# A change to a kernel

A Trainium2 kernel in raw Bass. Each change is traced through the code before it is run; then its result is given, and at the end why.

## The inputs

From the reference program:

~~~python
kernel_name = 'mk_sandwich_d1_jaxref_r4_2120cc'
_drawn_inputs = setup_inputs
def setup_inputs(seed: int=0):
    np.random.seed(seed)
    _w = jnp.asarray
    def _L0_attn_setup():
        import jax, jax.numpy as jnp
        import numpy as np
        DIM = 512
        HIDDEN = 1024
        BATCH = 4
        SEQ = 512
        key = jax.random.key(seed)
        ks = jax.random.split(key, 4)
        scale_in = 1.0 / np.sqrt(DIM)
        scale_out = 1.0 / np.sqrt(HIDDEN)
        return {'x': jax.random.normal(ks[0], (BATCH, SEQ, DIM), dtype=jnp.float32), 'W_in': jax.random.normal(ks[1], (HIDDEN, DIM), dtype=jnp.float32) * scale_in, 'b_in': jnp.zeros((HIDDEN,), dtype=jnp.float32), 'W_out': jax.random.normal(ks[2], (DIM, HIDDEN), dtype=jnp.float32) * scale_out, 'b_out': jnp.zeros((DIM,), dtype=jnp.float32), 'gamma': jnp.ones((HIDDEN,), dtype=jnp.float32), 'beta': jnp.zeros((HIDDEN,), dtype=jnp.float32)}
    _L0_attn_in = _L0_attn_setup()
    def _L0_ffn_setup():
        import jax, jax.numpy as jnp
        import numpy as np
        B, S, H, I = (1, 64, 512, 1536)
        def _quantized_matmul(x, w, scale):
            wq = w.astype(jnp.float8_e4m3fn).astype(x.dtype)
            y = jnp.einsum('bsi,io->bso', x, wq)
            return y * scale
        key = jax.random.key(seed)
        ks = jax.random.split(key, 7)
        return {'x': jax.random.normal(ks[0], (B, S, H), dtype=jnp.float32), 'gate_w': jax.random.normal(ks[1], (H, I), dtype=jnp.float32) * 0.02, 'up_w': jax.random.normal(ks[2], (H, I), dtype=jnp.float32) * 0.02, 'down_w': jax.random.normal(ks[3], (I, H), dtype=jnp.float32) * 0.02, 'gate_scale': jax.random.uniform(ks[4], (I,), dtype=jnp.float32, minval=0.5, maxval=1.5), 'up_scale': jax.random.uniform(ks[5], (I,), dtype=jnp.float32, minval=0.5, maxval=1.5), 'down_scale': jax.random.uniform(ks[6], (H,), dtype=jnp.float32, minval=0.5, maxval=1.5)}
    _L0_ffn_in = _L0_ffn_setup()
    _d = {'L0_attn_x': _L0_attn_in['x'], 'L0_attn_W_in': _L0_attn_in['W_in'], 'L0_attn_b_in': _L0_attn_in['b_in'], 'L0_attn_W_out': _L0_attn_in['W_out'], 'L0_attn_b_out': _L0_attn_in['b_out'], 'L0_attn_gamma': _L0_attn_in['gamma'], 'L0_attn_beta': _L0_attn_in['beta'], 'L0_ffn_gate_w': _L0_ffn_in['gate_w'], 'L0_ffn_up_w': _L0_ffn_in['up_w'], 'L0_ffn_down_w': _L0_ffn_in['down_w'], 'L0_ffn_gate_scale': _L0_ffn_in['gate_scale'], 'L0_ffn_up_scale': _L0_ffn_in['up_scale'], 'L0_ffn_down_scale': _L0_ffn_in['down_scale']}
    _x0 = _d['L0_attn_x']
    _d['L0_attn_x'] = jax.random.normal(jax.random.fold_in(jax.random.key(seed), 1), (2, 1024, 512), dtype=_x0.dtype)
    del _x0
    return _d
def setup_inputs(seed=0):
    import zlib
    import numpy as np
    out = dict(_drawn_inputs(seed))
    spreads = {'L0_attn_b_in': (0.0, 0.1),
     'L0_attn_b_out': (0.0, 0.1),
     'L0_attn_gamma': (1.0, 0.2),
     'L0_attn_beta': (0.0, 0.1)}
    factors = {}
    for name, (base, spread) in spreads.items():
        noise = np.random.default_rng([zlib.crc32(name.encode()), seed]).standard_normal(out[name].shape)
        drawn = base * np.exp(spread * noise) if base else spread * noise
        out[name] = jnp.asarray(drawn.astype(out[name].dtype))
    for name, factor in factors.items():
        out[name] = (out[name] * factor).astype(out[name].dtype)
    return out
~~~

## The kernel

This version passes the check below. Parts that the changes do not touch are left out, as marked.

~~~python
from contextlib import ExitStack
import concourse.bass as bass
from concourse import mybir
P = 128
F32 = mybir.dt.float32
F32R = mybir.dt.float32r
I32 = mybir.dt.int32
ALU = mybir.AluOpType
ACT = mybir.ActivationFunctionType
AX_X = mybir.AxisListType.X
LN_EPS = 1e-5
EXPONENT_BITS = 0x7F800000
LEAST_NORMAL = 2.0 ** -6
ROUNDING_CONSTANT = 1.5 * 2.0 ** 20
E4M3FN_OVERFLOW = 464.0
HUGE = 1e38
class Queue:
    def __init__(self):
        self.items = {"sync": [], "tensor": [], "vector": [], "scalar": [], "gpsimd": []}
        self.added = 0
    def add(self, engine, slot, emit, rank=1):
        self.added += 1
        self.items[engine].append((slot, rank, self.added, emit))
    def free_slots(self, engine, first, end):
        used = {int(slot) for slot, rank, _, _ in self.items[engine] if rank == 1}
        return iter([slot for slot in range(first, end) if slot not in used])
    def emit(self, engine, eng, n):
        for _, _, _, emit in sorted(self.items[engine], key=lambda item: item[:3]):
            emit(eng, n)
        take_out(eng)
TAKEN = {}
def take(eng, sem, count=1):
    seen = TAKEN.get(sem.name, (0, sem))[0] + count
    TAKEN[sem.name] = (seen, sem)
    eng.wait_ge(sem, seen)
def take_out_one(eng):
    if TAKEN:
        seen, sem = TAKEN.pop(next(iter(TAKEN)))
        eng.sem_inc(sem, -seen)
def take_out(eng):
    while TAKEN:
        take_out_one(eng)
def pass_on(eng, sem):
    eng.sem_inc(sem, 1)
def recurrent_sandwich_kernel(nc, x, w_in_t, w_out_t, b_in, beta, gamma, b_out, gate_w, up_w, down_w,
# ... lines 46 to 49 left out
    KD = dim // P
    KH = hidden // P
    KI = inner // P
    T = 128
    NB = seq // T
    CH = KH * batch
    TOK = batch * T
    SLICES = 4
    TS = T // SLICES
    HALF = dim // 2
    GROUPS = batch
    TH = T // GROUPS
    QUADS = KH // 4
# ... lines 63 to 65 left out
    with ExitStack() as ctx:
        def sb(name, shape, dt=F32):
            return ctx.enter_context(nc.sbuf_tensor(name, shape, dt))
        def ps(name, shape):
            return ctx.enter_context(nc.psum_tensor(name, shape, F32))
        def sem(name):
            return ctx.enter_context(nc.semaphore(name))
# ... lines 73 to 87 left out
        OWN = 3
# ... lines 89 to 98 left out
        NP = len(pieces)
# ... lines 100 to 114 left out
        NF = 3
        sigm = sb("sigm", [P, NF, TOK])
        gated = sb("gated", [P, NF, TOK])
        fused = sb("fused", [P, NF, TOK])
# ... lines 119 to 121 left out
        RAW = OWN + 1
# ... lines 123 to 130 left out
        NG = 3
# ... lines 132 to 181 left out
        s_fused = sem("s_fused")
        s_fused_hi = sem("s_fused_hi")
        s_fused_free = sem("s_fused_free")
        s_fused_split = sem("s_fused_split")
        s_fused_split_free = sem("s_fused_split_free")
# ... lines 187 to 195 left out
                def halves(eng, n, half=half):
                    eng.bn_stats(stats[w][:, b, half, :], src[:, b, half * HALF:(half + 1) * HALF]).then_inc(
                        s_self[w], 1)
                q.add("vector", halves_at[half], halves)
            def aggregate(eng, n):
                take(eng, s_self[w], 2)
                eng.bn_aggr(mean_var[w][:, b, :], stats[w][:, b, :, :].rearrange("p h s -> p (h s)")).then_inc(
                    s_mv[w], 1)
            q.add("vector", whole_at, aggregate)
            def root(eng, n):
                take(eng, s_mv[w])
                eng.tensor_scalar(var_eps[w][:, b:b + 1], mean_var[w][:, b, 1:2], LN_EPS, 1.0, ALU.add,
                                  ALU.mult).then_inc(s_pool_self, 1)
                take(eng, s_pool_self)
                eng.tensor_tensor(rstd[w][:, b:b + 1], var_eps[w][:, b:b + 1], minus_half[:, 0:1],
                                  ALU.pow).then_inc(s_rstd[w], 1)
            q.add("gpsimd", whole_at, root)
        def ln_apply(q, slot, w, dst, src, b, done, room=None):
            for half in range(2):
                def norm(eng, n, half=half, hs=slice(half * HALF, (half + 1) * HALF)):
                    if half == 0:
                        take(eng, s_rstd[w])
                        if room is not None:
                            take(eng, room)
                    eng.tensor_scalar(dst[:, b, hs], src[:, b, hs], mean_var[w][:, b, 0:1], rstd[w][:, b:b + 1],
                                      ALU.subtract, ALU.mult).then_inc(done, 1)
                q.add("vector", slot + half, norm)
# ... lines 223 to 238 left out
            def first_vector(eng, n):
                eng.memset(warm[:, :], 0.0).then_inc(s_warm, 1)
                eng.memset(factors[:, :, :], 0.0).then_inc(s_self["setup"], 1)
                eng.memset(pairs[:, 0, :, :], 0.0).then_inc(s_self["setup"], 1)
                take(eng, s_self["setup"], 2)
                pass_on(eng, s_setup)
            q.add("vector", 0, first_vector)
            def first_pool(eng, n):
                eng.memset(minus_half[:, :], -0.5).then_inc(s_pool_self, 1)
                take(eng, s_pool_self)
                take(eng, s_setup)
            q.add("gpsimd", 0, first_pool)
            def small_vector(eng, n):
                take(eng, s_small_in, 48)
                eng.tensor_tensor(u_bias[:, :], cols[:, 0, :], cols[:, 1, :], ALU.add).then_inc(s_self["setup"], 1)
                for b in range(batch):
                    eng.tensor_copy(factors[:, b:CH:batch, 1], cols[:, 2, :]).then_inc(s_self["setup"], 1)
                take(eng, s_self["setup"], 1 + batch)
                pass_on(eng, s_scale_ready)
            q.add("vector", 3, small_vector)
            def warm_up(eng, n):
                take(eng, s_warm)
                eng.activation(warm[:, 0:1], warm[:, 1:2], ACT.Sigmoid)
                take(eng, s_scale_ready)
            q.add("scalar", 0, warm_up)
        def late_loads(q, slots):
            def rows(eng, n):
                eng.dma_start(b_out_rows[:, :], b_out.to_broadcast([P, dim])).then_inc(s_const_in, 16)
                eng.dma_start(down_scale_rows[:, :], down_scale.to_broadcast([P, dim])).then_inc(s_const_in, 16)
            q.add("sync", slots[0], rows)
            for j in range(KH):
                def load(eng, n, j=j):
                    eng.dma_start(w_out_sb[:, j, :], w_out_t[j * P:(j + 1) * P, :]).then_inc(s_w_out_in, 16)
                q.add("sync", slots[j], load)
        GATE_UP_PIECES = NP - KI
        def by_pool(i):
            return i % 4 != 3 if i < GATE_UP_PIECES else i % 3 != 2
        LAST_POOL_GATE_UP = max(i for i in range(GATE_UP_PIECES) if by_pool(i))
        assert not by_pool(GATE_UP_PIECES - 1) and not by_pool(NP - 1)
        LOAD_AHEAD = 10
# ... lines 279 to 284 left out
            def load(eng, n):
                take(eng, s_raw_free[r])
                eng.dma_start(raw[r], src).then_inc(s_raw_in[r], 16)
            room_q, room_slot = room_at.get(i - RAW, (q, 0))
            q.add("sync", max(slot - LOAD_AHEAD, room_slot if room_q is q else -LOAD_AHEAD), load)
            def binade(eng, n):
                take(eng, s_raw_in[r], 16)
                eng.tensor_scalar(rounder[r].bitcast(I32), raw[r].bitcast(I32), EXPONENT_BITS, None,
                                  ALU.bitwise_and).then_inc(s_self["pieces"], 1)
            q.add("vector", slot, binade)
            for half in range(2):
                def peak(eng, n, hs=slice(half * HALF, (half + 1) * HALF), half=half):
                    eng.tensor_reduce(peaks[:, i, half:half + 1], raw[r][:, hs], AX_X, ALU.max,
                                      apply_absolute_value=True).then_inc(s_self["pieces"], 1)
                q.add("vector", next(slots), peak)
            def constant(eng, n):
                take(eng, s_self["pieces"], 3)
                eng.tensor_scalar(rounder[r], rounder[r], LEAST_NORMAL, ROUNDING_CONSTANT, ALU.max,
                                  ALU.mult).then_inc(s_piece_ready if on_pool else s_self["rounding"], 1)
# ... lines 304 to 309 left out
                def add_constant(eng, n, part=part, cs=slice(part * size, (part + 1) * size)):
                    if part == 0:
                        take(eng, s_piece_ready if on_pool else me)
                    eng.tensor_tensor(raw[r][:, cs], raw[r][:, cs], rounder[r][:, cs], ALU.add).then_inc(me, 1)
                q.add(who, slot if on_pool else next(slots), add_constant)
            for part in range(parts):
                def take_off(eng, n, part=part, cs=slice(part * size, (part + 1) * size)):
                    if part == 0:
                        take(eng, me, parts)
                    eng.tensor_tensor(dst[:, cs], raw[r][:, cs], rounder[r][:, cs], ALU.subtract).then_inc(me, 1)
                slot = slot if on_pool else next(slots)
                q.add(who, slot, take_off)
            def report(eng, n):
                take(eng, me, parts)
                if i < NP - RAW:
                    pass_on(eng, s_raw_free[r])
                if i == LAST_POOL_GATE_UP or i >= GATE_UP_PIECES:
                    pass_on(eng, s_converted[who])
# ... lines 328 to 341 left out
                def run_step(eng, n, i=i, step=step):
                    if i:
                        take(eng, s_self["setup"])
                    step(eng).then_inc(s_self["setup"], 1)
                q.add("vector", next(slots), run_step)
            def report(eng, n):
                take(eng, s_self["setup"])
                pass_on(eng, s_guarded)
            q.add("vector", next(slots), report)
        def before(q, at, load_next, first=False):
            for b in range(batch):
                if b == 0:
                    def arrived(eng, n):
                        take(eng, s_x_in, 16 * batch if first else 16)
# ... lines 356 to 360 left out
                def load(eng, n):
                    take(eng, s_x_in_free)
                    if isinstance(n, int):
                        src = x_blocks[load_next(n)]
                    else:
                        src = x_blocks[bass.ds(load_next(n), 1)].rearrange("o t b d -> (o t) b d")
                    eng.dma_start(x_in[:, :, :], src).then_inc(s_x_in, 16)
# ... lines 368 to 370 left out
                def transposes(eng, n, b=b, bank=bank):
                    if first and b == 0:
                        take(eng, s_ident_in, 16)
                    take(eng, s_x_norm, 2)
                    take(eng, s_gate_up_free[b])
                    for k in range(KD):
                        ins = eng.transpose(bank[:, k * P:(k + 1) * P], x_in[:, b, k * P:(k + 1) * P],
                                            ident[:, :])
                    ins.then_inc(s_t1, 1)
                q.add("tensor", at["t1"][b], transposes)
                for half in range(2):
                    def copy(eng, n, b=b, bank=bank, half=half):
                        if half == 0:
                            take(eng, s_t1)
                            if b == 0 and not first:
                                take(eng, s_x_norm_t_free)
                            if b == batch - 1:
                                pass_on(eng, s_x_in_free)
                        ks = slice(half * KD // 2, (half + 1) * KD // 2)
                        ins = eng.copy(x_norm_t[:, ks, b * P:(b + 1) * P],
                                       bank[:, half * HALF:(half + 1) * HALF].rearrange("p (k t) -> p k t", t=P))
                        if half == 1:
                            ins.then_inc(s_x_norm_t, 1)
# ... lines 394 to 398 left out
                def project(eng, n, m=m, bank=bank):
                    if m == 0:
                        take(eng, s_x_norm_t, batch)
                        for b in range(batch):
                            pass_on(eng, s_gate_up_free[b])
                    take(eng, s_wide_free[bank])
                    for jj in range(2):
                        j = 2 * m + jj
                        for k in range(KD):
                            ins = eng.matmul(wide[bank][:, jj * TOK:(jj + 1) * TOK],
                                             w_in_sb[:, k, j * P:(j + 1) * P], x_norm_t[:, k, :],
                                             start=(k == 0), stop=(k == KD - 1))
                    ins.then_inc(s_u_psum, 1)
                q.add("tensor", at["u"][m], project)
                for jj in range(2):
                    def add_bias(eng, n, m=m, bank=bank, jj=jj):
                        j = 2 * m + jj
                        if jj == 0:
                            take(eng, s_u_psum)
                            if m == 0:
                                take(eng, s_u_rows_free)
                            if m == KH // 2 - 1:
                                pass_on(eng, s_x_norm_t_free)
                        chains = slice(j * batch, (j + 1) * batch)
                        ins = eng.activation(u_rows[:, chains, :].rearrange("p b t -> p (b t)"),
                                             wide[bank][:, jj * TOK:(jj + 1) * TOK], ACT.Identity,
                                             bias=u_bias[:, j:j + 1])
                        if jj == 1:
                            ins.then_inc(s_wide_free[bank] if m < KH // 2 - 1 else s_u_rows, 1)
                    q.add("scalar", at["u_copy"][m] + jj, add_bias)
            def relay_u(eng, n):
                take(eng, s_u_rows)
                pass_on(eng, s_wide_free[(KH // 2 - 1) % 2])
            q.add("gpsimd", at["pairs"], relay_u)
        def first_u(q, at, g):
            for quad in range(QUADS):
                bank = quad % 2
                def project(eng, n, quad=quad, bank=bank):
                    if quad == 0:
                        take(eng, s_x_norm_t)
                        pass_on(eng, s_gate_up_free[g])
                    take(eng, s_wide_free[bank])
                    for jj in range(4):
                        j = 4 * quad + jj
                        if g == 0 and jj % 2 == 0:
                            take(eng, s_w_in_in[j // 2], 16)
                        for k in range(KD):
                            ins = eng.matmul(wide[bank][:, jj * P:(jj + 1) * P], w_in_sb[:, k, j * P:(j + 1) * P],
                                             x_norm_t[:, k, g * P:(g + 1) * P], start=(k == 0), stop=(k == KD - 1))
                    ins.then_inc(s_u_psum, 1)
                q.add("tensor", at["u"][quad], project)
                for jj in range(4):
                    def add_bias(eng, n, quad=quad, bank=bank, jj=jj):
                        j = 4 * quad + jj
                        if jj == 0:
                            take(eng, s_u_psum)
                        ins = eng.activation(
                            pairs[:, g * TH:(g + 1) * TH, j * batch:(j + 1) * batch, 1].rearrange("p t b -> p b t"),
                            wide[bank][:, jj * P:(jj + 1) * P].rearrange("p (b t) -> p b t", b=batch),
                            ACT.Identity, bias=u_bias[:, j:j + 1])
                        if jj == 3:
                            ins.then_inc(s_scalar_self, 1)
                            take(eng, s_scalar_self)
                            pass_on(eng, s_wide_free[bank])
                            if quad == QUADS - 1:
                                eng.sem_inc(s_pairs_u, SLICES // GROUPS)
                    q.add("scalar", at["u_copy"][quad] + jj, add_bias)
        def place_u(q, slot, s):
            def place(eng, n):
                ts = slice(s * TS, (s + 1) * TS)
                ins = eng.tensor_scalar(pairs[:, ts, :, 1].rearrange("p t c -> p c t"), u_rows[:, :, ts], 0.0, 1.0,
                                          ALU.add, ALU.mult)
                if s < SLICES - 1:
                    ins.then_inc(s_pairs_u, 1)
                else:
                    ins.then_inc(s_pool_self, 1)
                    take(eng, s_pool_self)
                    pass_on(eng, s_pairs_u)
                    pass_on(eng, s_u_rows_free)
            q.add("gpsimd", slot, place)
        def recurrence(q):
            for t in range(T):
                def pre_activation(eng, n, t=t):
                    if t:
                        take(eng, s_state)
                    else:
                        take(eng, s_pairs_u)
                    eng.tensor_tensor_scan(preact[:, t % 2, :, :].rearrange("p c k -> p (c k)"),
                                           factors[:, :, :].rearrange("p c k -> p (c k)"),
                                           pairs[:, t, :, :].rearrange("p c k -> p (c k)"), 0.0, ALU.mult,
                                           ALU.add).then_inc(s_preact, 1)
                    if t and t % TS == 0:
                        pass_on(eng, s_slice_done)
                    if t + 1 < T and (t + 1) % TS == 0:
                        take(eng, s_pairs_u)
                    take_out_one(eng)
                q.add("vector", t, pre_activation, rank=-2)
                def state(eng, n, t=t):
                    if t == 0:
                        take(eng, s_slice_copied)
                    take(eng, s_preact)
                    eng.activation(pairs[:, (t + 1) % T, :, 0], preact[:, t % 2, :, 1], ACT.Tanh).then_inc(s_state, 1)
                    if t + 1 < T and (t + 1) % TS == 0:
                        take(eng, s_slice_copied)
                    take_out_one(eng)
                q.add("scalar", t, state, rank=-1)
            def end_vector(eng, n):
                take(eng, s_state)
                pass_on(eng, s_slice_done)
            q.add("vector", T, end_vector, rank=2)
        def copy_states(q, slot, s, tell=False, by_time=False):
            def collect(eng, n):
                take(eng, s_slice_done)
                if s == 0:
                    take(eng, s_states_free)
                def rows(begin, end):
                    if not by_time:
                        return states[:, :, begin:end]
                    g = begin // TH
                    return states_by_time[:, :, g, :, begin - g * TH:end - g * TH]
                def of_pairs(begin, end):
                    if not by_time:
                        return pairs[:, begin:end, :, 0].rearrange("p t c -> p c t")
                    return pairs[:, begin:end, :, 0].rearrange("p t (j b) -> p j b t", b=batch)
                first, last = s * TS + 1, (s + 1) * TS + 1
                end = min(last, T)
                ins = eng.tensor_scalar(rows(first - 1, end - 1), of_pairs(first, end), 0.0, 1.0, ALU.add, ALU.mult)
                if last > T:
                    ins = eng.tensor_scalar(rows(T - 1, T), of_pairs(0, 1), 0.0, 1.0, ALU.add, ALU.mult)
                if tell:
                    ins.then_inc(s_pool_self, 1)
                    take(eng, s_pool_self)
                    pass_on(eng, s_states)
                    pass_on(eng, s_slice_copied)
                else:
                    ins.then_inc(s_slice_copied, 1)
            q.add("gpsimd", slot, collect)
        LAG = 3
        GATE_UP_SLOTS = 3.75
        DOWN_SLOTS = 1.87
        def down_chunk(q, i, slot, first=False):
            f = i % NF
            def products(eng, n):
                take(eng, s_fused_split)
                if first:
                    take(eng, s_converted["gpsimd" if by_pool(GATE_UP_PIECES + i) else "vector"])
                for b in range(batch):
                    if i == 0:
                        take(eng, s_wide_free[2 + b])
                    for part in (fused_hi, fused_lo):
                        ins = eng.matmul(wide[2 + b][:, :], part[:, f, b * P:(b + 1) * P], down_q[:, i, :],
                                         start=(i == 0 and part is fused_hi),
                                         stop=(i == KI - 1 and part is fused_lo))
                    if i == KI - 1:
                        ins.then_inc(s_z_psum, 1)
                if i < KI - 1:
                    ins.then_inc(s_fused_split_free, 1)
            q.add("tensor", slot, products)
        def gate_up_products(q, i, slot, first=False, by_time=False):
            g = i % NG
            def products(eng, n):
                if i == 0:
                    take(eng, s_x1_split, batch)
                    for b in range(batch):
                        pass_on(eng, s_wide_free[b if by_time else 2 + b])
                    if first:
                        take(eng, s_guarded)
                        take(eng, s_converted["gpsimd"])
                take(eng, s_gate_up_free[g])
                for v, w_q in enumerate((gate_q, up_q)):
                    for k in range(KD):
                        for part in (x1_hi, x1_lo):
                            ins = eng.matmul(gate_up[g][:, v, :], w_q[:, k, i * P:(i + 1) * P], part[:, k, :],
                                             start=(k == 0 and part is x1_hi),
                                             stop=(k == KD - 1 and part is x1_lo))
                ins.then_inc(s_gate_up, 1)
            q.add("tensor", slot, products)
        def gate_up_use(q, i, sigmoid_at, silu_at, up_at, high_at):
            g = i % NG
            f = i % NF
            def sigmoid(eng, n):
                take(eng, s_gate_up)
                if i == KI - 1:
                    pass_on(eng, s_x1_split_free)
                eng.activation(sigm[:, f, :], gate_up[g][:, 0, :], ACT.Sigmoid,
                               scale=gate_scale_cols[:, i:i + 1]).then_inc(s_sigm, 1)
            q.add("scalar", sigmoid_at, sigmoid)
            def silu(eng, n):
                take(eng, s_sigm)
                eng.scalar_tensor_tensor(out=gated[:, f, :], in0=gate_up[g][:, 0, :],
                                         scalar=gate_scale_cols[:, i:i + 1], in1=sigm[:, f, :], op0=ALU.mult,
                                         op1=ALU.mult).then_inc(s_self["fused"], 1)
            q.add("vector", silu_at, silu)
            def times_up(eng, n):
                take(eng, s_self["fused"])
                take(eng, s_fused_free)
                eng.scalar_tensor_tensor(out=fused[:, f, :], in0=gate_up[g][:, 1, :],
                                         scalar=up_scale_sb[:, i:i + 1], in1=gated[:, f, :], op0=ALU.mult,
                                         op1=ALU.mult).then_inc(s_fused, 1)
            q.add("vector", up_at, times_up)
            def high(eng, n):
                take(eng, s_fused)
                pass_on(eng, s_gate_up_free[g])
                take(eng, s_fused_split_free)
                eng.copy(fused_hi[:, f, :], fused[:, f, :]).then_inc(s_fused_hi, 1)
            q.add("scalar", high_at, high)
            def low(eng, n):
                take(eng, s_fused_hi)
                eng.tensor_tensor(fused_lo[:, f, :], fused[:, f, :], fused_hi[:, f, :].bitcast(F32),
                                  ALU.subtract).then_inc(s_pool_self, 1)
                take(eng, s_pool_self)
                pass_on(eng, s_fused_free)
                pass_on(eng, s_fused_split)
            q.add("gpsimd", high_at, low)
        CHUNKS_IN_TIME = KI - 1
        DOWN_IN_TIME = CHUNKS_IN_TIME - LAG
        def ffn_chunks(q, at, begin, end, used, first=False, by_time=False, beside=True):
            for i in range(begin, end):
                slot = at + GATE_UP_SLOTS * (i - begin) + DOWN_SLOTS * max(0, i - max(begin, LAG))
                gate_up_products(q, i, slot, first, by_time)
                if i >= LAG:
                    down_chunk(q, i - LAG, slot + GATE_UP_SLOTS, first)
                if i < used:
                    if beside:
                        c = int(slot + 4.7)
                        gate_up_use(q, i, c, c + 2, c + 3, c + (5 if i < LAG else 4))
                    else:
                        c = slot + GATE_UP_SLOTS
                        gate_up_use(q, i, c, c + 1.2, c + 1.4, c + 2.4)
            if end == KI:
                for i in range(KI - LAG, KI):
                    down_chunk(q, i, slot + 6)
        def ffn_rest(q, at):
            gate_up_products(q, KI - 1, -2)
            gate_up_use(q, KI - 2, *at["next_to_last"])
            gate_up_use(q, KI - 1, *at["last"])
            for i in range(DOWN_IN_TIME, KI):
                down_chunk(q, i, -1 if i < KI - 2 else at["down"])
        def project_y(q, slot, b, first=False, by_time=False):
            def project(eng, n):
                if first and b == 0:
                    take(eng, s_w_out_in, 16 * KH)
                if b == 0 or by_time:
                    take(eng, s_states)
                take(eng, s_wide_free[b])
                for j in range(KH):
                    if by_time:
                        rows = states_by_time[:, j, b, :, :].rearrange("p b t -> p (b t)")
                    else:
                        rows = states[:, j * batch + b, :]
                    ins = eng.matmul(wide[b][:, :], rows, w_out_sb[:, j, :], start=(j == 0), stop=(j == KH - 1))
                ins.then_inc(s_y_psum, 1)
            q.add("tensor", slot, project)
        def load_last_residual(q, slot):
            def load(eng, n):
                take(eng, s_x_res_free, 2)
                for b in range(batch):
                    eng.dma_start(x_res[b * TH:(b + 1) * TH, :, :],
                                  x_blocks[NB - 1][:, b, :].rearrange("(g t) d -> t g d", g=GROUPS)
                                  ).then_inc(s_x_res, 16)
            q.add("sync", slot, load)
        def load_residual(q):
            def load(eng, n):
                take(eng, s_x_res_free, 2)
                if isinstance(n, int):
                    src = x_blocks[n - 1]
                else:
                    src = x_blocks[bass.ds(n - 1, 1)].rearrange("o t b d -> (o t) b d")
                eng.dma_start(x_res[:, :, :], src).then_inc(s_x_res, 16)
            q.add("sync", 0, load)
        def norms(q, at, b, by_time=False):
            for half in range(2):
                def add_bias(eng, n, b=b, half=half):
                    hs = slice(half * HALF, (half + 1) * HALF)
                    if half == 0:
                        take(eng, s_y_psum)
                        if b == batch - 1:
                            pass_on(eng, s_states_free)
                    eng.tensor_tensor(y[:, b, hs], wide[b][:, hs], b_out_rows[:, hs],
                                      ALU.add).then_inc(s_self["y"], 1)
                q.add("vector", at["y_copy"][b] + half, add_bias)
            def free_bank(eng, n, b=b):
                take(eng, s_self["y"], 2)
                pass_on(eng, s_wide_free[b])
            q.add("vector", at["y_copy"][b] + 2, free_bank)
            c = at["y_copy"][b]
            ln_stats(q, (c + 2, c + 3), c + 4, "y", y, b)
            ln_apply(q, at["y_norm"][b], "y", y, y, b, s_y_norm)
            def residual(eng, n, b=b):
                take(eng, s_y_norm, 2)
                if b == 0:
                    take(eng, s_x_res, 16 * batch if by_time else 16)
                eng.tensor_tensor(x_res[:, b, :], y[:, b, :], x_res[:, b, :], ALU.add).then_inc(s_x1, 1)
            q.add("gpsimd", at["y_norm"][b] + 1, residual)
            def arrived(eng, n, b=b):
                take(eng, s_x1)
            c = at["r"][b]
            q.add("vector", c, arrived)
            ln_stats(q, (c, c + 1), c + 2, "r", x_res, b)
            ln_apply(q, at["r_norm"][b], "r", x1_norm, x_res, b, s_x1_norm, room=s_x1_norm_free)
        def transpose_and_split(q, at, b, by_time=False):
            bank = b if by_time else 2 + b
            t2 = at["t2"][b]
            def transposes(eng, n, b=b, bank=bank):
                take(eng, s_x1_norm, 2)
                take(eng, s_wide_free[bank])
                for k in range(KD):
                    ins = eng.transpose(wide[bank][:, k * P:(k + 1) * P], x1_norm[:, b, k * P:(k + 1) * P],
                                        ident[:, :])
                ins.then_inc(s_t2, 1)
            q.add("tensor", t2, transposes)
            for half in range(2):
                ks = slice(half * KD // 2, (half + 1) * KD // 2)
                def high(eng, n, b=b, bank=bank, half=half, ks=ks):
                    if half == 0:
                        take(eng, s_t2)
                        pass_on(eng, s_x1_norm_free)
                        if b == batch - 1:
                            pass_on(eng, s_x_res_free)
                        if b == 0:
                            take(eng, s_x1_split_free)
                    eng.copy(x1_hi[:, ks, b * P:(b + 1) * P],
                             wide[bank][:, half * HALF:(half + 1) * HALF].rearrange("p (k t) -> p k t", t=P)
                             ).then_inc(s_x1_hi, 1)
                q.add("scalar", at["t2_high"][b] + half, high)
            for half in range(2):
                ks = slice(half * KD // 2, (half + 1) * KD // 2)
                def low(eng, n, b=b, bank=bank, half=half, ks=ks):
                    if half == 0:
                        take(eng, s_x1_hi, 2)
                    ins = eng.tensor_tensor(
                        x1_lo[:, ks, b * P:(b + 1) * P],
                        wide[bank][:, half * HALF:(half + 1) * HALF].rearrange("p (k t) -> p k t", t=P),
                        x1_hi[:, ks, b * P:(b + 1) * P].bitcast(F32), ALU.subtract)
                    if half == 1:
                        ins.then_inc(s_x1_split, 1)
                q.add("vector", at["t2_high"][b] + 2 + half, low)
        def keep_x1(q, slot):
            def keep(eng, n):
                eng.tensor_scalar(x1[:, :, :].rearrange("p b d -> p (b d)"),
                                  x_res[:, :, :].rearrange("p b d -> p (b d)"), 0.0, 1.0, ALU.add,
                                  ALU.mult).then_inc(s_pool_self, 1)
                take(eng, s_pool_self)
                pass_on(eng, s_x_res_free)
            q.add("gpsimd", slot, keep)
        def tail(q, at, last=False):
            for b in range(batch):
                c = at["z_copy"][b]
                for half in range(2):
                    def rescale(eng, n, b=b, half=half):
                        hs = slice(half * HALF, (half + 1) * HALF)
                        if half == 0 and b == 0:
                            take(eng, s_out_stored, 16)
                        if half == 0:
                            take(eng, s_z_psum)
                            if b == batch - 1:
                                pass_on(eng, s_fused_split_free)
                        eng.tensor_tensor(z[:, b, hs], wide[2 + b][:, hs], down_scale_rows[:, hs],
                                          ALU.mult).then_inc(s_self["z"], 1)
                    q.add("vector", c + half, rescale)
                def free_bank(eng, n, b=b):
                    take(eng, s_self["z"], 2)
                    pass_on(eng, s_wide_free[2 + b])
                q.add("vector", c + 2, free_bank)
                ln_stats(q, at["z_halves"][b], at["z_whole"][b], "z", z, b)
                ln_apply(q, at["z_norm"][b], "z", z, z, b, s_z_norm_self if last and b == batch - 1 else s_z_norm)
                if last and b == batch - 1:
                    for half in range(2):
                        def last_residual(eng, n, b=b, half=half, hs=slice(half * HALF, (half + 1) * HALF)):
                            if half == 0:
                                take(eng, s_z_norm_self, 2)
                            eng.tensor_tensor(z[:, b, hs], z[:, b, hs], x1[:, b, hs], ALU.add).then_inc(
                                s_last_ready, 1)
                        q.add("vector", at["residual"] + half, last_residual)
                    continue
                def residual(eng, n, b=b):
                    take(eng, s_z_norm, 2)
                    ins = eng.tensor_tensor(z[:, b, :], z[:, b, :], x1[:, b, :], ALU.add)
                    if last or b == batch - 1:
                        ins.then_inc(s_pool_self, 1)
                        take(eng, s_pool_self)
                        pass_on(eng, s_out_ready)
                q.add("gpsimd", at["z_norm"][b] + 1, residual)
            def store(eng, n):
                take(eng, s_out_ready)
                if isinstance(n, int):
                    dst = out_blocks[n - 2]
                else:
                    dst = out_blocks[bass.ds(n - 2, 1)].rearrange("o t b d -> (o t) b d")
                eng.dma_start(dst, z[:, :, :]).then_inc(s_out_stored, 16)
            def store_by_time(eng, n):
                for g in range(GROUPS):
                    if g < GROUPS - 1:
                        take(eng, s_out_ready)
                    else:
                        take(eng, s_last_ready, 2)
                    for b in range(batch):
                        eng.dma_start(out_blocks[NB - 1][g * TH:(g + 1) * TH, b, :], z[b * TH:(b + 1) * TH, g, :]
                                      ).then_inc(s_last_stored, 16)
            q.add("sync", at["z_norm"][-1] + 2, store_by_time if last else store)
        AT_BEFORE = {"x_halves": ((4, 5), (8, 9)), "x_whole": (10, 10), "x_norm": (16, 18), "t1": (23, 23),
                     "t1_copy": (25, 26, 27, 28), "u": (43, 50, 58, 66), "u_copy": (51, 59, 67, 74), "pairs": 75}
        AT_REST = {"next_to_last": (0, 2, 3, 5), "last": (4, 6, 7, 8), "down": 24}
        AT_AFTER = {"y": (0, 28), "y_copy": (23, 44), "y_norm": (30, 51), "r": (36, 56), "r_norm": (41, 61),
                    "t2": (57, 65), "t2_high": (57, 66), "keep": 68}
        AT_FFN = 73
        AT_TAIL = {"z_copy": (28, 32), "z_halves": ((34, 35), (38, 39)), "z_whole": (40, 40),
                   "z_norm": (53, 64)}
        START_BEFORE = {"x_halves": ((0, 1), (4, 5)), "x_whole": (2, 6), "x_norm": (7, 9), "t1": (20, 27),
                        "t1_copy": (22, 23, 28, 29), "u": (26, 30), "u_copy": (30, 34), "pieces": 13}
        FIRST_U = {"u": (0, 1), "u_copy": (8, 16)}
# ... lines 810 to 813 left out
        AT_LAST = {"y": (66, 0), "x_res": 72, "y_copy": (87, 15), "y_norm": (97, 19.9), "r": (104, 23),
# ... lines 815 to 819 left out
        AT_FFN_LAST = 39
        AT_TAIL_LAST = {"z_copy": (0, 5), "z_halves": ((2, 3), (8, 9)), "z_whole": (4, 10), "z_norm": (6.5, 12),
# ... lines 822 to 876 left out
        PIECES_START, PIECES_FIRST = 5, 27
# ... lines 878 to 891 left out
        second = period(1, True, True, False, lambda n: n + 2)
        second.add("vector", 0, lambda eng, n: take(eng, s_const_in, 64), rank=-3)
        slots = second.free_slots("vector", 1, T)
        guard_weights(second, slots, 0, GATE_UP_PIECES, up_q[:, KD - 1, inner - 1:inner])
# ... lines 896 to 899 left out
        def last_weights(eng, n):
            for i in range(DOWN_IN_TIME, KI):
                take(eng, s_converted["gpsimd" if by_pool(GATE_UP_PIECES + i) else "vector"])
            take(eng, s_guarded)
# ... lines 904 to 910 left out
        def run(name, eng):
            for q, n, turns in periods:
                if turns == 1:
                    q.emit(name, eng, n)
                else:
                    with eng.Fori(n, n + turns) as turn:
                        q.emit(name, eng, turn)
        block = ctx.enter_context(nc.Block())
        @block.sync
        def _(eng):
            for s in s_raw_free + [s_x_res_free, s_x_res_free]:
                eng.sem_inc(s, 1)
            run("sync", eng)
            eng.wait_ge(s_last_stored, 16 * batch * GROUPS)
        @block.tensor
        def _(eng):
            for s in s_wide_free + s_gate_up_free:
                eng.sem_inc(s, 1)
            run("tensor", eng)
        @block.vector
        def _(eng):
            for s, count in ((s_x1_norm_free, batch), (s_fused_free, NF), (s_out_stored, 16)):
                eng.sem_inc(s, count)
            run("vector", eng)
        @block.scalar
        def _(eng):
            for s, count in ((s_x_norm_t_free, 1), (s_u_rows_free, 1), (s_x1_split_free, 1),
                             (s_fused_split_free, NF),
                             (s_slice_copied, SLICES)):
                eng.sem_inc(s, count)
            run("scalar", eng)
        @block.gpsimd
        def _(eng):
            for s, count in ((s_states_free, 1),):
                eng.sem_inc(s, count)
            run("gpsimd", eng)
def kernel(**inputs):
# ... lines 948 to 952 left out
    def columns(v):
        return _np.ascontiguousarray(v.reshape(-1, P).T)
# ... lines 955 to 972 left out
    args = [nc.dram_tensor(name, v.shape, _mybir.dt.from_np(v.dtype), kind="ExternalInput").ap()
            for name, v in arrays.items()]
    shape = a["L0_attn_x"].shape
    args.append(nc.dram_tensor("out", shape, _mybir.dt.float32, kind="ExternalOutput").ap())
# ... lines 977 to 980 left out
~~~

## The check

Each version is built for the chip and then run in the instruction-level simulator with its race detector on. The run must end, and the outputs must be finite and agree with the reference within bounds. A version can fail by a data race, a semaphore race, a deadlock, NaN or inf, wrong values, a read of memory that it has not written, or a refusal by the build. The simulator fills memory that was never written with NaN and refuses most reads of bytes that still belong to an earlier tile.

## Change 1, to the kernel above

~~~diff
--- before.py
+++ after.py
@@ -596,9 +596,11 @@
                                          scalar=up_scale_sb[:, i:i + 1], in1=gated[:, f, :], op0=ALU.mult,
                                          op1=ALU.mult).then_inc(s_fused, 1)
             q.add("vector", up_at, times_up)
-            def high(eng, n):
+            def release(eng, n):
                 take(eng, s_fused)
                 pass_on(eng, s_gate_up_free[g])
+            q.add("scalar", min(up_at + 1, high_at), release, rank=0)
+            def high(eng, n):
                 take(eng, s_fused_split_free)
                 eng.copy(fused_hi[:, f, :], fused[:, f, :]).then_inc(s_fused_hi, 1)
             q.add("scalar", high_at, high)
~~~

### Trace

1. The diff has one hunk, in `gate_up_use`. The scalar closure `high` is cut in two. `release` takes `s_fused` and passes on `s_gate_up_free[g]`; it sits at slot `min(up_at + 1, high_at)`, rank 0. `high` keeps the take of `s_fused_split_free` and the copy `fused[:, f, :]` to `fused_hi[:, f, :]` at `high_at`, rank 1. Objects touched: `s_fused`, `s_gate_up_free`, the `gate_up[g]` banks, `fused` and `fused_hi`. No shape changes and no operand is new.

2. Slots by hand. In the `beside` form the call is `(c, c+2, c+3, c+5 or c+4)`. For i>=3, `release` and `high` are both at c+4, and rank 0 sorts before rank 1. For i<3, `release` is at c+4 and `high` at c+5. With `AT_FFN = 73`, c is 77, 81, 85 for i=0,1,2, so releases are at 81, 85, 89 and highs at 82, 86, 90. A middle trip, i=5: slot = 73+18.75+3.74 = 95.49, c = 100, both at 104. In the other form, `c + 1.4 + 1` and `c + 2.4` differ by rounding at most, and `min` never puts `release` later. In `ffn_rest`, next_to_last gives 4 and 5; last gives 8 and 8. `release` always precedes its own `high`.

3. Does `high` still read finished bytes? The writer is `times_up`, whose completion does `.then_inc(s_fused, 1)`. The wait now stands in `release`, earlier on the same scalar stream, and the copy cannot be issued before the sequencer has passed that wait. `f` and `g` are bound per call of `gate_up_use`, so no late loop value is captured. The write is ordered before the read by `take(eng, s_fused)`.

4. Can the bank be given away while it is still read? Readers of the chunk's products in `gate_up[g]` are `sigmoid` (scalar), `silu` and `times_up` (vector). `silu` waits `s_sigm`, `times_up` waits `s_self["fused"]`, and `s_fused` rises on the completion of `times_up`. All three are finished when `release` passes its wait. `high` reads only `fused` in SBUF. The earlier token therefore exposes no PSUM access, though products i=3 to 5 may start sooner.

5. Is the count of `s_fused` upset? For i=0, `state` 82 can stand between `release` (81) and `high` (82, rank 1), and it ends with `take_out_one`. If that pops `s_fused` it subtracts exactly what was taken, `eng.sem_inc(sem, -seen)`, and the next `take` waits for 1. If it is not popped, the next waits for 2. `high` makes no further wait on `s_fused`. There is still one take per chunk, on one engine, matching one vector increment. A next increment landing around the subtraction is only added; the sum is the same.

6. Can the earlier wait close a cycle? For i=0, `times_up` is at vector slot 80, `release` at scalar 81 after `state` 81. That `state` needs `pre_activation` 81, which already follows `times_up` on the vector queue. Besides `state` 82, whose consumer `pre_activation` 83 also follows `times_up` of i=0, the scalar item overtaken is `sigmoid` for i=1 at slot 81, rank 1; its consumer `silu` is at vector 83, behind `times_up` of i=0. In `ffn_rest`, release of chunk 10 goes ahead of `sigmoid` of chunk 11 at slot 4; chunk 11's `silu` is at 6, chunk 10's `times_up` at 3. No dependency runs backwards.

7. `times_up` also takes `s_fused_free`, seeded with `NF` = 3. Chunk 3 therefore needs `low` of chunk 0 on gpsimd, fed by `high` of chunk 0 at 82, long before `release` of chunk 3. The split leaves the take of `s_fused_split_free` behind the bank token, as it was before the change, so a late down product does not hold back its own chunk's bank token. The earlier token relaxes the tensor queue.

8. Does `s_gate_up_free[g]` ever hold tokens from different sources at once? Seeds are 1 each on tensor. `transposes` takes one, and `project` or `first_u` gives it back on the same engine. Products take one and only the matching `release` returns it. The token circulates singly, so no wait can be met by the wrong increment.

9. `free_slots` counts only rank 1 items, so `release` shifts no filler slot; `high` stays rank 1. The body of `period` is left out, so the slots passed there are not all visible; the sort key and `min` hold for any values with `up_at` before `high_at`.

10. The riskiest new situation is `gate_up_products` overwriting a bank one slot sooner for early chunks. The line closing it is `take(eng, s_fused)` ahead of `pass_on(eng, s_gate_up_free[g])`. No fault was met; the version is expected to pass.

Verdict before the run: it passes the check (chance of passing: 94 in 100).

### Result

The version passed the check.

## Why change 1 passed

A near version failed with a data race:

~~~text
RaceCondition: Single-core race (core 0)
WRITE(fused) without proper synchronization with prior op READ(fused) which is Activation instruction #1317, but this WRITE is only synchronized with Activation instructions through #1316.
Prior Instruction I-7635 : ACT TensorCopy wait:S[s_fused_split_free]>=1 out=[dt.float32r@fused_hi_set+256:[[768, 128], [1, 256]]] in=[dt.float32@fused_set+256:[[768, 128], [1, 256]]]  update:S[s_fused_hi]++1
[cut]
~~~

From that version to this one:

~~~diff
--- before.py
+++ after.py
@@ -600,5 +600,5 @@
                 take(eng, s_fused)
                 pass_on(eng, s_gate_up_free[g])
-            q.add("scalar", up_at + 1, release, rank=0)
+            q.add("scalar", min(up_at + 1, high_at), release, rank=0)
             def high(eng, n):
                 take(eng, s_fused_split_free)
~~~

`high` no longer waits for `s_fused` itself. It is safe if `release`, which holds `take(eng, s_fused)`, stands earlier on the scalar stream. The place where that could break is any call with `up_at + 1` above `high_at`. The line that keeps it right is `min(up_at + 1, high_at)` with `rank=0`: on a tie, `sorted` by slot and rank puts `release` ahead of `high` at rank 1. The bank token is safe too, because `s_fused` rises only when `times_up`, the last reader of `gate_up[g]`, completes.

The near version used plain `up_at + 1`. Its message names an Activation copy from `fused` to `fused_hi` at offset 256 (f = 1) whose only printed wait is `s_fused_split_free`. It had read `fused` before a later WRITE that was ordered only through Activation #1316, while the read is #1317. The likely writer is `times_up` of the same chunk, since `high` had run ahead of its `release`. The message does not name it.

Which call put the slots in that order is not printed. The printed calls give at most a tie, apart from a possible rounding difference between `c + 1.4` plus 1 and `c + 2.4`. That the read in `high` must be ordered after the write in `times_up` comes from the code, and the message shows a read and a write of `fused` left unordered.

On a chip. No chip run of this version is shown, and a pass in the simulator leaves that open.

The trace in hindsight. The forecast was right. Step 2 decided it: `min` never puts `release` after its own `high`, and rank 0 settles ties. Step 3 then closes the read of `fused`, and step 4 the bank. The recounted values hold: c = 77, 81, 85 for the first chunks and c = 100 with both items at 104 for i = 5. Step 9 rested on the left-out body of `period`, but its argument about `min` does not need those slots. The near run shows that some call really does need the `min`; whether through the rounding that step 2 allows for or through slots that are not printed stays open. The pass settles the simulator's view of the doubts in steps 5, 6 and 8 on the token counts and possible cycles.

To carry over. When a wait is split off into its own item in a slot-sorted queue, check that its sort key is no greater than that of every item relying on it, for all slot arguments, ties and fractional slots included.
